# A change to a kernel

A Trainium2 kernel in raw Bass. Each change is traced through the code before it is run; then its result is given, and at the end why.

## The inputs

From the reference program:

~~~python
kernel_name = 'mk_xattn_ffn_d1_seqx_r8_817af8'
~~~

The reference program's inputs, by name, type and shape:

~~~text
x: float32 [8, 256, 128]
ctx_1024: float32 [8, 256, 128]
L0_xattn_Wi_w: float32 [8, 384]
L0_xattn_Wi_b: float32 [8]
L0_xattn_Wf_w: float32 [8, 384]
L0_xattn_Wf_b: float32 [8]
L0_xattn_gn_w: float32 [128]
L0_xattn_gn_b: float32 [128]
L0_ffn_router_w: float32 [128, 8]
L0_ffn_w1: float32 [8, 128, 128]
L0_ffn_w2: float32 [8, 128, 128]
L0_ffn_shared_gate_up: float32 [128, 256]
L0_ffn_shared_down: float32 [128, 128]
L0_ffn_shared_gate_w: float32 [128, 1]
~~~

## The kernel

This version passes the check below. Parts that the changes do not touch are left out, as marked.

~~~python
import numpy as np
from contextlib import ExitStack
import concourse.bass as bass
from concourse import mybir
B, S, D = 8, 256, 128
H, HD = 8, 16
E = 8
P = 128
C = 64
NT = B * S // P
TPB = S // P
NC = S // C
VW = HD + 1
HW = H * VW
GRP = 4
NG = NT // GRP
FIRST = (0, 2)
COUNT = (2, 6)
ROW0 = (0, 64)
BH = ROW0[1] + COUNT[1] * H
SLOTS = BH // H
LOGS = 8
EARLY = 4
QB = 4
W1P = 5
EPS = 1e-5
NEG = -1e30
NP = 3
KG = H * NP
KM = KG + NP
KE = KM + C
KR = 96
NF = B // 2
NS = E + 1
NH = E + 2
WIDE = 2 * S
K_ID = 0
K_IOTA = K_ID + P
K_ONE = K_IOTA + E
K_HALF = K_ONE + 1
K_MASK = K_HALF + TPB * H
K_COLS = K_MASK + HW
def xattn_moe(nc, x_d, ctx_d, wi_d, wf_d, bi_d, bf_d, gnw_d, gnb_d, router_d, gate_d, w1_d, w2_d, gu_d,
# ... lines 44 to 46 left out
    ALU, ACT, AX = mybir.AluOpType, mybir.ActivationFunctionType, mybir.AxisListType
    ctx = ExitStack()
    with ctx:
        def sb(name, shape, dt=f32):
            return ctx.enter_context(nc.sbuf_tensor(name, shape, dt))
        def sem(name):
            return ctx.enter_context(nc.semaphore(name))
# ... lines 54 to 95 left out
        T_EM, T_WQ, T_WK = 0, 2, 4
# ... lines 97 to 102 left out
        mr = sb("mr", [P, 2, H, S], bf16)
        qblk = sb("qblk", [P, QB, 2, H, S], f16)
        dd = sb("dd", [P, 2, TPB, H, C])
        ct = sb("ct", [P, 2, TPB, H, C])
# ... lines 107 to 139 left out
        comb = sb("comb", [P, 2, GRP, NS])
        hh = sb("hh", [P, NS, WIDE])
        ob = xs
        ident = const[:, K_ID:K_ID + P]
        iota = const[:, K_IOTA:K_IOTA + E]
        mask = const[:, K_MASK:K_MASK + HW]
        one = const[:, K_ONE:K_ONE + 1]
        neghalf = const[:, K_HALF:K_HALF + TPB * H]
        bank = [ctx.enter_context(nc.psum_tensor(f"bank{i}", [P, 512], f32)) for i in range(8)]
        pS, pP, pC, pX = bank[0], bank[1], bank[2], bank[3]
        pO, pH = bank[4:6], bank[6:8]
        pD = (pS, pP)
        def pairs_bank(b, t):
            return pH[t] if b < EARLY else pD[t]
        def scores_bank(b, t):
            return pO[0] if b < EARLY and t else pS
        QBANK = (pH[0], pO[0], pH[0], pO[0])
        CBANK = (pH[1], pO[1], pH[1], pO[1])
        ROWS = (pP, pO[0])
        FACT = (pC, pO[1])
        consts_in, gatew_in, bias_in, gn_in, ffn_in = sem("consts_in"), sem("gatew_in"), sem("bias_in"), \
            sem("gn_in"), sem("ffn_in")
        x_in = [sem(f"x_in{g}") for g in range(NG)]
        ctx_in = [sem(f"ctx_in{g}") for g in range(NG)]
        m_in, q_in = sem("m_in"), [sem(f"q_in{i}") for i in range(B // 2)]
        outer_in, w1_in, out_done = sem("outer_in"), sem("w1_in"), sem("out_done")
        g_in = [sem(f"g_in{b}") for b in range(B)]
        zeros_set, zeros_late, ones_set = sem("zeros_set"), sem("zeros_late"), sem("ones_set")
        stats1_ready, var1_ready, rstd1_ready = sem("stats1_ready"), sem("var1_ready"), sem("rstd1_ready")
        shift1_ready = [sem(f"shift1_ready{g}") for g in range(NG)]
        q_ready = [sem(f"q_ready{g}") for g in range(NG)]
        qT_done, kT_done, qT_hi, kT_hi, qT_lo, kT_lo = (sem(n) for n in (
            "qT_done", "kT_done", "qT_hi", "kT_hi", "qT_lo", "kT_lo"))
        qT_copied = sem("qT_copied")
        wgT_done, wgT_copied, wg_split = sem("wgT_done"), sem("wgT_copied"), sem("wg_split")
        gates_done, gtok_ready, gateT_done = sem("gates_done"), sem("gtok_ready"), sem("gateT_done")
        abs_ready, exp_ready, ln_ready, forget_ready = sem("abs_ready"), sem("exp_ready"), sem("ln_ready"), \
            sem("forget_ready")
        csum_ready, gg_ready, m_ready, negR_ready, md_ready = sem("csum_ready"), sem("gg_ready"), sem("m_ready"), \
            sem("negR_ready"), sem("md_ready")
        fac_ready, em_ready = sem("fac_ready"), sem("em_ready")
        gplanes_ready, mplanes_ready, pairs_done = sem("gplanes_ready"), sem("mplanes_ready"), sem("pairs_done")
        tokT_done, tok_ready = sem("tokT_done"), sem("tok_ready")
        w1_hi, w1_lo, wr_split = sem("w1_hi"), sem("w1_lo"), sem("wr_split")
        dve_chain, pool_chain = sem("dve_chain"), sem("pool_chain")
        cen_ready, vcen_done, vx_ready, kw_ready, decay_ready = sem("cen_ready"), sem("vcen_done"), sem("vx_ready"), sem("kw_ready"), \
            sem("decay_ready")
        scores_done, ct_ready = sem("scores_done"), sem("ct_ready")
        state_done, cst_ready, intra_done, inter_done = sem("state_done"), sem("cst_ready"), sem("intra_done"), \
            sem("inter_done")
# ... lines 190 to 207 left out
        def rows_of(hf):
            return slice(ROW0[hf], ROW0[hf] + COUNT[hf] * H)
        def batches_of(hf):
            return slice(FIRST[hf], FIRST[hf] + COUNT[hf])
        def slots_of(hf):
            return slice(ROW0[hf] // H, ROW0[hf] // H + COUNT[hf])
        def part(b):
            return 1 if b >= FIRST[1] else 0
        def batch_rows(b):
            a = ROW0[part(b)] + (b - FIRST[part(b)]) * H
            return slice(a, a + H)
        def wait_root(eng, b):
            if b < LOGS:
                eng.wait_ge(root_ready, b + 1)
            else:
                eng.wait_ge(rstd_ready, b - LOGS + 1)
        def tiles_of(g):
            return slice(g * GRP, (g + 1) * GRP)
        def tokens_of(g):
            return slice(g * GRP * P, (g + 1) * GRP * P)
        @block.sync
        def _(sp):
            def load_x(g):
                sp.dma_start(xs[:, tiles_of(g), :], x_v[:, tiles_of(g), :]).then_inc(x_in[g], 16)
            def load_ctx(g):
                sp.dma_start(cx[:, tiles_of(g), :], c_v[:, tiles_of(g), :]).then_inc(ctx_in[g], 16)
            def q_planes(i, part):
                if i % 2:
                    sp.wait_ge(zeros_late, QB - 1)
                else:
                    sp.wait_ge(zeros_set, 1)
                    sp.wait_ge(zeros_late, 1)
                sp.wait_ge(qT_hi, i + 1)
                sp.wait_ge(qT_lo, i + 1)
                if i >= 2:
                    sp.wait_ge(scores_done, TPB * (2 * i - 2))
                k = 2 * i % QB
                for h in range(part * H // 2, (part + 1) * H // 2):
                    r = slice(h * HD, (h + 1) * HD)
                    sp.dma_start(qblk[r, k:k + 2, :, h, :],
                                 qT2[r, 2 * i:2 * i + 2])\
                        .then_inc(q_in[i], 16)
            def m_plane(i, p):
                sp.wait_ge(mplanes_ready, NP * part(2 * i) + p + 1)
                r = slice(batch_rows(2 * i).start, batch_rows(2 * i + 1).stop)
                sp.dma_start(mr[KG + p:KG + p + 1, 0:2], pm[r, p]).then_inc(m_in, 16)
            def g_rows(b):
                sp.wait_ge(outer_in, 48)
                sp.wait_ge(gplanes_ready, part(b) + 1)
                sp.dma_start(gl[0:KG, b * S:(b + 1) * S],
                             pg[batch_rows(b)].rearrange("h p s -> h (p s)")).then_inc(g_in[b], 16)
            def m_rows(i):
                sp.wait_ge(outer_in, 48)
                if i:
                    sp.wait_ge(pairs_done, TPB * 2 * i)
                m_plane(i, 0)
                m_plane(i, 1)
            def m_row(i):
                m_plane(i, 2)
            def load_outer():
                sp.dma_start(gl[0:KR, :].bitcast(u16), gl_d).then_inc(outer_in, 16)
                for k in range(2):
                    sp.dma_start(mr[0:KR, k].rearrange("k h s -> k (h s)").bitcast(u16), mr_d).then_inc(outer_in, 16)
            def load_norm():
                sp.dma_start(gnw[:, :], gnw_d).then_inc(gn_in, 16)
                sp.dma_start(gnb[:, :], gnb_d).then_inc(gn_in, 16)
            def load_up():
                sp.dma_start(w1[:, 0:E, :], w1_d.rearrange("e d f -> d e f")).then_inc(w1_in, 16)
                sp.dma_start(w1[:, E:E + 2, :], gu_d.rearrange("d (g f) -> d g f", g=2)).then_inc(w1_in, 16)
            def load_down():
                sp.dma_start(wr[:, 0:E], router_d).then_inc(ffn_in, 16)
                sp.dma_start(wr[:, E:E + 1], gate_d).then_inc(ffn_in, 16)
                sp.dma_start(w2[:, 0:E, :], w2_d.rearrange("e f d -> f e d")).then_inc(ffn_in, 16)
                sp.dma_start(w2[:, E, :], down_d).then_inc(ffn_in, 16)
            def store(f):
                if f == NF - 1:
                    sp.wait_ge(acc_half, 1)
                    sp.dma_start(o_v[:, f * GRP:f * GRP + TPB, :], ob[:, f * GRP:f * GRP + TPB]).then_inc(out_done, 16)
                else:
                    sp.wait_ge(acc_ready, NS * (f + 1))
                    sp.dma_start(o_v[:, tiles_of(f), :], ob[:, tiles_of(f)]).then_inc(out_done, 16)
            load_x(0)
            load_ctx(0)
            load_x(1)
            load_ctx(1)
            load_x(2)
            load_ctx(2)
            load_x(3)
            load_ctx(3)
            sp.dma_start(bi[:, :], bi_d).then_inc(bias_in, 16)
            sp.dma_start(bf[:, :], bf_d).then_inc(bias_in, 16)
            load_outer()
            load_norm()
            q_planes(0, 0)
            q_planes(0, 1)
            load_down()
            load_up()
            g_rows(0)
            m_rows(0)
            g_rows(1)
            m_row(0)
            q_planes(1, 0)
            q_planes(1, 1)
            m_rows(1)
            m_row(1)
            g_rows(2)
            g_rows(3)
            g_rows(4)
            g_rows(5)
            g_rows(6)
            g_rows(7)
            q_planes(2, 0)
            q_planes(2, 1)
            m_rows(2)
            m_row(2)
            q_planes(3, 0)
            q_planes(3, 1)
            m_rows(3)
            m_row(3)
            store(0)
            store(1)
# ... lines 329 to 332 left out
        def _(pool):
            G = nc.gpsimd
            chain = [0]
            def link(ins):
                chain[0] += 1
                ins.then_inc(pool_chain, 1)
                pool.wait_ge(pool_chain, chain[0])
            def root(g):
                s = tiles_of(g)
                pool.wait_ge(consts_in, 16)
                pool.wait_ge(var1_ready, g + 1)
                G.tensor_tensor(rs1[:, s], ve1[:, s], neghalf[:, 0:GRP], ALU.pow).then_inc(rstd1_ready, 1)
            def shift(g):
                s = tiles_of(g)
                pool.wait_ge(rstd1_ready, g + 1)
                G.tensor_tensor(sh1[:, s], nm1[:, s], rs1[:, s], ALU.mult).then_inc(shift1_ready[g], 1)
            def g_planes(hf):
                r = rows_of(hf)
                link(G.memset(settled[:, :], 0.0))
                pool.wait_ge(gg_ready, hf + 1)
                link(G.tensor_copy(pg[r, 0], gg[r, :]))
                link(G.tensor_tensor(gres[r, :], gg[r, :], pg[r, 0], ALU.subtract))
                link(G.tensor_copy(pg[r, 1], gres[r, :]))
                G.tensor_tensor(pg[r, 2], gres[r, :], pg[r, 1], ALU.subtract).then_inc(gplanes_ready, 1)
                pool.wait_ge(gplanes_ready, hf + 1)
            def weighted_values(b):
                k = b % 2
                pool.wait_ge(vx_ready, b * TPB // GRP + 1)
                pool.wait_ge(tok_ready, part(b) + 1)
                if b >= 2:
                    pool.wait_ge(state_done, b - 1)
                for v in range(4):
                    a = b * TPB + (1 if v == 3 else 0)
                    G.tensor_tensor(
                        kw[:, k, v, :, 0:HD], vx[:, a, :, 0:HD],
                        tok[:, T_WK + v, b, :].rearrange("p (h o) -> p h o", o=1).to_broadcast([P, H, HD]),
                        ALU.mult)
                G.tensor_copy(kw[:, k, :, :, HD], tok[:, T_WK:T_WK + 4, b, :]).then_inc(kw_ready, 1)
            def residual_bias(b):
                pool.wait_ge(gn_in, 32)
                pool.wait_ge(x_in[b * TPB // GRP], 16)
                for t in range(b * TPB, (b + 1) * TPB):
                    ins = G.tensor_tensor(xg[:, t], xs[:, t], gnb[:, :], ALU.add)
                ins.then_inc(xg_ready, 1)
            def times_weight(b):
                k = b % 2
                pool.wait_ge(gn_in, 32)
                pool.wait_ge(y_ready, b + 1)
                if b >= 2:
                    pool.wait_ge(x2_ready, b - 1)
                G.tensor_tensor(yw[:, k].rearrange("p t (h d) -> p t h d", h=H), y[:, k, :, :, 0:HD],
                                gnw[:, :].rearrange("p (o h d) -> p o h d", o=1, h=H)
                                .to_broadcast([P, TPB, H, HD]), ALU.mult).then_inc(yw_ready, 1)
            def head_root(b):
                pool.wait_ge(ve_ready, b + 1)
                if b >= 2:
                    pool.wait_ge(x2_ready, b - 1)
                G.tensor_tensor(rstd[:, b % 2], ve[:, b % 2], neghalf, ALU.pow).then_inc(rstd_ready, 1)
            def residual(b):
# ... lines 392 to 395 left out
                link(G.tensor_tensor(yh, yh, rstd[:, k].rearrange("p (m o) -> p m o", o=1)
                                     .to_broadcast([P, TPB * H, HD]), ALU.mult))
                pool.wait_ge(xg_ready, b + 1)
                s = slice(b * TPB, (b + 1) * TPB)
                G.tensor_tensor(x2[:, s], yw[:, k], xg[:, s], ALU.add).then_inc(x2_ready, 1)
            def token_root(b):
                s = slice(b * TPB, (b + 1) * TPB)
                pool.wait_ge(ve2_ready, b + 1)
                G.tensor_tensor(rs2[:, s], ve2[:, s], neghalf[:, 0:TPB], ALU.pow).then_inc(rstd2_ready, 1)
            def token_shift(b):
                s = slice(b * TPB, (b + 1) * TPB)
                pool.wait_ge(rstd2_ready, b + 1)
                G.tensor_tensor(sh2[:, s], nm2[:, s], rs2[:, s], ALU.mult).then_inc(shift2_ready, 1)
            def w1_low(i):
                n = NH // W1P
                pool.wait_ge(w1_hi, 1)
                G.tensor_tensor(w12[:, 1, i * n:(i + 1) * n], w1[:, i * n:(i + 1) * n],
                                w12[:, 0, i * n:(i + 1) * n], ALU.subtract).then_inc(w1_lo, 1)
            def clear_planes(k):
                G.memset(qblk[:, k].rearrange("p a h s -> p (a h s)").bitcast(f32), 0.0).then_inc(zeros_late, 1)
            G.memset(vx[:, :, :, HD:VW], 1.0).then_inc(ones_set, 1)
            G.memset(wk[:, :, :], 0.0).then_inc(ones_set, 1)
            G.memset(wq[:, 0:C], 0.0).then_inc(ones_set, 1)
            G.memset(ti[0:C, 0, :, :], 0.0).then_inc(ones_set, 1)
            G.memset(gtok[:, :, :, COUNT[0]:ROW0[1] // H], 0.0).then_inc(ones_set, 1)
            clear_planes(1)
            root(0)
            shift(0)
            root(1)
            root(2)
            shift(2)
            clear_planes(2)
            clear_planes(3)
            root(3)
            g_planes(0)
            weighted_values(0)
            weighted_values(1)
            g_planes(1)
            residual_bias(0)
            w1_low(0)
            weighted_values(2)
            weighted_values(3)
            times_weight(0)
            residual_bias(1)
            w1_low(1)
            w1_low(2)
            w1_low(3)
            w1_low(4)
            residual(0)
            weighted_values(4)
# ... lines 446 to 472 left out
            times_weight(5)
            residual(5)
            times_weight(6)
            token_root(5)
            token_shift(5)
            times_weight(7)
            residual(6)
            residual(7)
            token_root(6)
            token_shift(6)
            token_root(7)
            token_shift(7)
        @block.scalar
        def _(act):
            A = nc.scalar
            def exp_table():
                A.preload_act_table_set("natural_log_exp_and_others")
            def silu_table():
                A.preload_act_table_set("silu_and_others")
            def normalise(g):
                act.wait_ge(shift1_ready[g], 1)
                for t in range(g * GRP, (g + 1) * GRP):
                    ins = A.activation(q[:, t], xs[:, t], ACT.Identity, bias=sh1[:, t:t + 1],
                                       scale=rs1[:, t:t + 1])
                ins.then_inc(q_ready[g], 1)
            def ctx_high(g):
                act.wait_ge(kT_done, g + 1)
                A.copy(kT2[:, 0, tokens_of(g)], CBANK[g][:, :]).then_inc(kT_hi, 1)
            def centred(g):
                act.wait_ge(vcen_done, g + 1)
                A.copy(vx[:, tiles_of(g), :, 0:HD].rearrange("p t h d -> p (t h) d"),
                       CBANK[g][:, :].rearrange("p (m d) -> p m d", d=HD)).then_inc(vx_ready, 1)
            def q_high(g):
                act.wait_ge(qT_done, g + 1)
                A.copy(qT2[:, 2 * g:2 * g + 2, 0, :],
                       QBANK[g][:, :].rearrange("p (b s) -> p b s", b=2)).then_inc(qT_hi, 1)
            def q_copy(g):
                act.wait_ge(qT_lo, g + 1)
                A.copy(qT[:, tokens_of(g)], QBANK[g][:, :]).then_inc(qT_copied, 1)
            def magnitude(hf):
                r = rows_of(hf)
                act.wait_ge(bias_in, 32)
                act.wait_ge(gateT_done, hf + 1)
                A.activation(absf[r, :], ROWS[hf][r, S:2 * S], ACT.Abs, bias=bf[r, :]).then_inc(abs_ready, 1)
            def softplus(hf):
                r = rows_of(hf)
                act.wait_ge(abs_ready, hf + 1)
                A.activation(ef[r, :], absf[r, :], ACT.Exp, scale=-1.0).then_inc(exp_ready, 1)
                act.wait_ge(exp_ready, hf + 1)
                A.activation(lf[r, :], ef[r, :], ACT.Ln, bias=one[r, :]).then_inc(ln_ready, 1)
            def factors(hf):
                r = rows_of(hf)
                act.wait_ge(ones_set, 4)
                act.wait_ge(negR_ready, hf + 1)
                for n in range(NC - 1):
                    A.activation(wk[r, n, 0:(n + 1) * C], gg[r, 0:(n + 1) * C], ACT.Exp,
                                 bias=negR[r, n:n + 1])
                    ins = A.activation(wq[r, (n + 1) * C:(n + 2) * C], mm[r, (n + 1) * C:(n + 2) * C],
                                       ACT.Exp, bias=mm[r, (n + 1) * C - 1:(n + 1) * C], scale=-1.0)
                ins.then_inc(fac_ready, 1)
            def floor_factor(hf):
                r = rows_of(hf)
                act.wait_ge(md_ready, hf + 1)
                A.activation(em[r, :], md[r, :], ACT.Exp, scale=-1.0).then_inc(em_ready, 1)
            def decay(b, t):
                act.wait_ge(pairs_done, TPB * b + t + 1)
                if b >= 2:
                    act.wait_ge(ct_ready, TPB * (b - 2) + t + 1)
                A.activation(dd[:, b % 2, t].rearrange("p h i -> p (h i)"), pairs_bank(b, t)[:, :], ACT.Exp)\
                    .then_inc(decay_ready, 1)
            def square(b):
                act.wait_ge(y_ready, b + 1)
                if b >= 2:
                    act.wait_ge(ve_ready, b - 1)
                A.activation(sq[:, b % 2], y[:, b % 2, :, :, 0:HD].rearrange("p t h d -> p (t h) d"),
                             ACT.Square).then_inc(sq_ready, 1)
            def head_log(b):
                act.wait_ge(ve_ready, b + 1)
                if b >= 2:
                    act.wait_ge(rough_ready, b - 1)
                A.activation(lnv[:, b % 2], ve[:, b % 2], ACT.Ln).then_inc(log_ready, 1)
            def head_exp(b):
                act.wait_ge(log_ready, b + 1)
                if b >= 2:
                    act.wait_ge(root_ready, b - 1)
                A.activation(rough[:, b % 2], lnv[:, b % 2], ACT.Exp, scale=-0.5).then_inc(rough_ready, 1)
            def normalise_again(b):
                act.wait_ge(shift2_ready, b + 1)
                for t in range(b * TPB, (b + 1) * TPB):
                    ins = A.activation(xn[:, t], x2[:, t], ACT.Identity, bias=sh2[:, t:t + 1],
                                       scale=rs2[:, t:t + 1])
                ins.then_inc(xn_ready, 1)
            def w1_high():
                act.wait_ge(w1_in, 32)
                A.copy(w12[:, 0], w1[:, :, :]).then_inc(w1_hi, 1)
            def xn_high(f):
                act.wait_ge(xnT_done, f + 1)
                if f >= 2:
                    act.wait_ge(hid_done, NH * (f - 1))
                A.copy(xnT2[:, f % 2, 0], pX[:, :]).then_inc(xnT_hi, 1)
            def router_exp(f):
                act.wait_ge(lm_ready, f + 1)
                A.activation(ex[:, :], lm[:, :], ACT.Exp).then_inc(ex_ready, 1)
            def silu(f, e):
                act.wait_ge(hid_done, NH * f + e + 1)
                if f >= 1:
                    act.wait_ge(down_done, NS * (f - 1) + e + 1)
                A.activation(hh[:, e], pH[e % 2][:, :], ACT.Silu).then_inc(silu_ready, 1)
            act.dma_start(const[:, :], const_d).then_inc(consts_in, 16)
            act.dma_start(wg[0:H, :], wi_d).then_inc(gatew_in, 16)
            act.dma_start(wg[H:2 * H, :], wf_d).then_inc(gatew_in, 16)
            exp_table()
            ctx_high(0)
            normalise(0)
            ctx_high(1)
            centred(0)
            q_high(0)
            ctx_high(2)
            q_copy(0)
            centred(1)
            normalise(2)
            q_high(1)
            ctx_high(3)
            magnitude(0)
            q_copy(1)
            softplus(0)
            q_high(2)
            centred(2)
            centred(3)
            q_high(3)
            q_copy(2)
            factors(0)
            q_copy(3)
            floor_factor(0)
            magnitude(1)
            softplus(1)
            decay(0, 0)
            decay(0, 1)
            factors(1)
            decay(1, 0)
            decay(1, 1)
            floor_factor(1)
            w1_high()
            square(0)
            decay(2, 0)
            head_log(0)
            decay(2, 1)
            head_exp(0)
            square(1)
            decay(3, 0)
            decay(3, 1)
            head_log(1)
            head_exp(1)
# ... lines 626 to 630 left out
            square(3)
            decay(4, 0)
            decay(4, 1)
            head_log(3)
            decay(5, 0)
            head_exp(3)
            xn_high(0)
            decay(5, 1)
            normalise_again(2)
            router_exp(0)
            decay(6, 0)
            silu_table()
            silu(0, 0)
            square(4)
            silu(0, 1)
            exp_table()
            decay(6, 1)
            normalise_again(3)
            decay(7, 0)
            head_log(4)
            decay(7, 1)
            xn_high(1)
            head_exp(4)
# ... lines 654 to 719 left out
        def _(pe):
            PAIR = ((0, 0), (1, 0), (0, 1))
            scored, paired, paired_late, summing = [0], [-1], [-1], [0]
            def turn_weights():
                pe.wait_ge(gatew_in, 32)
                for i in range(3):
                    ins = pe.transpose(pC[:, i * 16:(i + 1) * 16], wg[:, i * D:(i + 1) * D],
                                       ident[0:2 * H, 0:2 * H])
                ins.then_inc(wgT_done, 1)
            def turn_ctx(g):
                pe.wait_ge(ctx_in[g], 16)
                if g >= 2:
                    pe.wait_ge(vx_ready, g - 1)
                for t in range(GRP):
                    ins = pe.transpose(CBANK[g][:, t * P:(t + 1) * P], cx[:, g * GRP + t], ident)
                ins.then_inc(kT_done, 1)
            def centre(g):
                pe.wait_ge(cen_ready, 1)
                pe.wait_ge(kT_lo, g + 1)
                for t in range(GRP):
                    for u in range(2):
                        ins = pe.matmul(CBANK[g][:, t * P:(t + 1) * P],
                                        kT2[:, u, (g * GRP + t) * P:(g * GRP + t + 1) * P], cen[:, :],
                                        start=(u == 0), stop=(u == 1))
                ins.then_inc(vcen_done, 1)
            def turn_q(g):
                pe.wait_ge(q_ready[g], 1)
                if g >= 2:
                    pe.wait_ge(qT_copied, g - 1)
                for t in range(GRP):
                    ins = pe.transpose(QBANK[g][:, t * P:(t + 1) * P], q[:, g * GRP + t, :], ident)
                ins.then_inc(qT_done, 1)
            def gates(hf, g):
                pe.wait_ge(wg_split, 1)
                pe.wait_ge(qT_lo, g + 1)
                pe.wait_ge(kT_lo, g + 1)
                if hf:
                    pe.wait_ge(gtok_ready, 1)
                for t in range(g * GRP, (g + 1) * GRP):
                    c = (t - FIRST[hf] * TPB) * 2 * H
                    s = slice(t * P, (t + 1) * P)
                    h = slice(t % TPB * P, (t % TPB + 1) * P)
                    for j in range(2):
                        for i, (u, v) in enumerate(PAIR):
                            src = kT2[:, u, s] if j else qT2[:, t // TPB, u, h]
                            ins = pe.matmul(pX[:, c:c + 2 * H], src, wg2[:, v, j],
                                            start=(i + j == 0), stop=(i == 2 and j == 1))
                ins.then_inc(gates_done, 1)
            def turn_gates(hf):
                pe.wait_ge(gtok_ready, hf + 1)
                if hf:
                    pe.wait_ge(ones_set, 5)
                    pe.wait_ge(qT_copied, NG)
                for i in range(2):
                    for t in range(TPB):
                        ins = pe.transpose(ROWS[hf][0:rows_of(hf).stop, (i * TPB + t) * P:(i * TPB + t + 1) * P],
                                           gtok[:, i, t, 0:slots_of(hf).stop].rearrange("p b h -> p (b h)"),
                                           ident)
                ins.then_inc(gateT_done, 1)
            def turn_factors(hf):
                r = rows_of(hf)
                pe.wait_ge(fac_ready, hf + 1)
                pe.wait_ge(em_ready, hf + 1)
                if hf:
                    pe.wait_ge(vx_ready, NG)
                else:
                    pe.wait_ge(wgT_copied, 1)
                parts = [em[r, 0:P], em[r, P:S], wq[r, 0:P], wq[r, P:S],
                         wk[r, 0, 0:P], wk[r, 1, 0:P], wk[r, 2, 0:P], wk[r, 2, P:S]]
                for i, part in enumerate(parts):
                    ins = pe.transpose(FACT[hf][:, i * COUNT[hf] * H:(i + 1) * COUNT[hf] * H], part, ident[r, r])
                ins.then_inc(tokT_done, 1)
            def pairs(b, t):
                k = b % 2
                if t == 0:
                    pe.wait_ge(g_in[b], 16)
                    pe.wait_ge(m_in, 16 * NP * (b // 2 + 1))
                if b == 0:
                    pe.wait_ge(qT_copied, 3)
                    pe.wait_ge(vx_ready, 3)
                elif b < EARLY:
                    pe.wait_ge(decay_ready, TPB * (b - 1) + t + 1)
                elif t == 0:
                    pe.wait_ge(decay_ready, TPB * b - 1)
                    pe.wait_ge(ct_ready, scored[0])
                    paired[0] = b
                else:
                    pe.wait_ge(decay_ready, TPB * b)
                    pe.wait_ge(y_ready, summing[0])
                    paired_late[0] = b
                for half in range(2):
                    n = TPB * t + half
                    a = b * S + n * C
                    ins = pe.matmul(pairs_bank(b, t)[half * C:(half + 1) * C, :], gl[0:KE, a:a + C],
                                    mr[0:KE, k, :, n * C:(n + 1) * C], start=True, stop=True)
                ins.then_inc(pairs_done, 1)
            def scores(b, t):
                k = b % 2
                if t == 0:
                    pe.wait_ge(q_in[b // 2], 16 * H)
                if b >= EARLY:
                    pe.wait_ge(decay_ready, TPB * paired[0] + 1)
                    pe.wait_ge(ct_ready, scored[0])
                elif b:
                    pe.wait_ge(ct_ready, TPB * (b - 1) + t + 1)
                elif t:
                    pe.wait_ge(gg_ready, 2)
                scored[0] += 1
                for i, (u, v) in enumerate(PAIR):
                    for half in range(2):
                        n = TPB * t + half
                        a = b * S + n * C
                        ins = pe.matmul(scores_bank(b, t)[half * C:(half + 1) * C, :], kT2[:, u, a:a + C],
                                        qblk[:, b % QB, v, :, n * C:(n + 1) * C],
                                        start=(i == 0), stop=(i == 2))
                ins.then_inc(scores_done, 1)
            def states(b):
                k = b % 2
                pe.wait_ge(kw_ready, b + 1)
                if b:
                    pe.wait_ge(ti_ready, b)
                else:
                    pe.wait_ge(tok_ready, 1)
                pe.matmul(pC[:, 0:3 * HW], cx[:, b * TPB], kw[:, k, 0:3].rearrange("p n h v -> p (n h v)"),
                          start=True, stop=False)
                pe.matmul(pC[:, 2 * HW:3 * HW], cx[:, b * TPB + 1], kw[:, k, 3].rearrange("p h v -> p (h v)"),
                          start=False, stop=True).then_inc(state_done, 1)
# ... lines 847 to 856 left out
            def intra(b, t):
                k = b % 2
                pe.wait_ge(ct_ready, TPB * b + t + 1)
                if t == 0:
                    pe.wait_ge(vx_ready, b * TPB // GRP + 1)
                    pe.wait_ge(ones_set, 4)
                    if b == 0:
                        pe.wait_ge(gg_ready, 1)
                    if paired_late[0] >= EARLY:
                        pe.wait_ge(decay_ready, TPB * paired_late[0] + 2)
                    if b >= 1:
# ... lines 868 to 875 left out
            def xn_turn(f):
                pe.wait_ge(xn_ready, 2 * (f + 1))
                if f == 0:
                    pe.wait_ge(gtok_ready, 2)
                else:
                    pe.wait_ge(lg_ready, f)
                for t in range(GRP):
                    ins = pe.transpose(pX[:, t * P:(t + 1) * P], xn[:, f * GRP + t], ident)
                ins.then_inc(xnT_done, 1)
            def logits(f):
                pe.wait_ge(wr_split, 1)
                pe.wait_ge(xnT_lo, f + 1)
                for t in range(GRP):
                    s = slice(t * P, (t + 1) * P)
                    for i, (u, v) in enumerate(PAIR):
                        ins = pe.matmul(pX[:, t * NS:(t + 1) * NS], xnT2[:, f % 2, u, s], wr2[:, v],
                                        start=(i == 0), stop=(i == 2))
                ins.then_inc(logits_done, 1)
            def hidden(f, e):
                pe.wait_ge(xnT_lo, f + 1)
                if f == 0 and e < 2:
                    pe.wait_ge(w1_lo, W1P)
                    pe.wait_ge(decay_ready, TPB * (EARLY - 1) + e + 1)
                elif e >= 2:
                    pe.wait_ge(silu_ready, NS * f + e - 1)
                elif e == 0:
                    pe.wait_ge(silu_ready, NS * f)
                else:
                    pe.wait_ge(up_ready, f)
                for i, (u, v) in enumerate(PAIR):
                    ins = pe.matmul(pH[e % 2][:, :], w12[:, u, e], xnT2[:, f % 2, v],
                                    start=(i == 0), stop=(i == 2))
                ins.then_inc(hid_done, 1)
            def down(f, e):
                n = NS * f + e
                if e < E:
                    pe.wait_ge(silu_ready, n + 1)
                else:
                    pe.wait_ge(up_ready, f + 1)
                if n >= 2:
                    pe.wait_ge(acc_ready, n - 1)
                elif n == 0:
                    pe.wait_ge(ffn_in, 16 * 4)
                    pe.wait_ge(ct_ready, TPB * EARLY)
                else:
                    pe.wait_ge(tok_ready, 2)
                if n < NF * NS - 1:
                    for t in range(GRP):
                        ins = pe.matmul(pO[n % 2][:, t * P:(t + 1) * P], hh[:, e, t * P:(t + 1) * P], w2[:, e],
                                        start=True, stop=True)
                    ins.then_inc(down_done, 1)
                else:
                    pe.wait_ge(ct_ready, TPB * B)
                    for t in range(TPB):
                        ins = pe.matmul(pO[n % 2][:, t * P:(t + 1) * P], hh[:, e, t * P:(t + 1) * P], w2[:, e],
                                        start=True, stop=True)
                    ins.then_inc(down_half, 1)
                    for t in range(TPB, GRP):
                        ins = pe.matmul(pS[:, t * P:(t + 1) * P], hh[:, e, t * P:(t + 1) * P], w2[:, e],
                                        start=True, stop=True)
                    ins.then_inc(down_done, 1)
            pe.wait_ge(consts_in, 16)
            turn_ctx(0)
            turn_weights()
            turn_ctx(1)
            centre(0)
            turn_q(0)
            turn_ctx(2)
            centre(1)
            gates(0, 0)
            turn_q(1)
            turn_ctx(3)
            turn_gates(0)
            turn_q(2)
            gates(1, 1)
            centre(2)
            centre(3)
            turn_q(3)
            gates(1, 2)
            gates(1, 3)
            turn_gates(1)
            turn_factors(0)
            pairs(0, 0)
            pairs(0, 1)
            states(0)
            pairs(1, 0)
            pairs(1, 1)
            scores(0, 0)
            inter(0)
            scores(0, 1)
            turn_factors(1)
            states(1)
            intra(0, 0)
            scores(1, 0)
            intra(0, 1)
            scores(1, 1)
            inter(1)
            pairs(2, 0)
            pairs(2, 1)
            intra(1, 0)
# ... lines 976 to 1107 left out
        def _(dve):
            V = nc.vector
            chain = [0]
            def step(ins):
                chain[0] += 1
                ins.then_inc(dve_chain, 1)
            def settle():
                dve.wait_ge(dve_chain, chain[0])
            def link(ins):
                step(ins)
                settle()
            def over(ap, n):
                m = ap.shape[1]
                return ap.rearrange("p (m o) -> p m o", o=1).to_broadcast([ap.shape[0], m, n])
            def stats(g):
                dve.wait_ge(x_in[g], 16)
                for t in range(g * GRP, (g + 1) * GRP):
                    ins = V.bn_stats(st1[:, t], xs[:, t])
                ins.then_inc(stats1_ready, 1)
            def moments(g):
                dve.wait_ge(stats1_ready, g + 1)
                for t in range(g * GRP, (g + 1) * GRP):
                    step(V.bn_aggr(mv1[:, t], st1[:, t]))
                settle()
                s = tiles_of(g)
                V.tensor_scalar(nm1[:, s], mv1[:, s, 0], -1.0, None, ALU.mult)
                V.tensor_scalar(ve1[:, s], mv1[:, s, 1], EPS, None, ALU.add).then_inc(var1_ready, 1)
            def split_gate_weights():
                dve.wait_ge(wgT_done, 1)
                V.tensor_copy(wgT[:, :, :].rearrange("p i g -> p (i g)"), pC[:, 0:48]).then_inc(wgT_copied, 1)
                dve.wait_ge(wgT_copied, 1)
                step(V.tensor_copy(wgs[:, 0], wgT[:, 0]))
                link(V.tensor_tensor(wgs[:, 1], wgT[:, 1], wgT[:, 2], ALU.add))
                link(V.tensor_copy(wg2[:, 0], wgs[:, :, :]))
                V.tensor_tensor(wg2[:, 1], wgs[:, :, :], wg2[:, 0], ALU.subtract).then_inc(wg_split, 1)
            def ctx_low(g):
                dve.wait_ge(kT_hi, g + 1)
                V.tensor_tensor(kT2[:, 1, tokens_of(g)], CBANK[g][:, :], kT2[:, 0, tokens_of(g)], ALU.subtract)\
                    .then_inc(kT_lo, 1)
            def q_low(g):
                dve.wait_ge(qT_hi, g + 1)
                V.tensor_tensor(qT2[:, 2 * g:2 * g + 2, 1, :], QBANK[g][:, :].rearrange("p (b s) -> p b s", b=2),
                                qT2[:, 2 * g:2 * g + 2, 0, :], ALU.subtract)\
                    .then_inc(qT_lo, 1)
            def normalise(g):
                dve.wait_ge(rstd1_ready, g + 1)
                for t in range(g * GRP, (g + 1) * GRP):
                    ins = V.tensor_scalar(q[:, t], xs[:, t], mv1[:, t, 0:1], rs1[:, t:t + 1], ALU.subtract, ALU.mult)
                ins.then_inc(q_ready[g], 1)
            def centring():
                dve.wait_ge(consts_in, 16)
                V.scalar_tensor_tensor(cen[:, :].rearrange("p (h d) -> p h d", h=H),
                                       mask.rearrange("p (h v) -> p h v", h=H)[:, :, 0:HD], -(HD ** -0.5),
                                       ident.rearrange("p (h d) -> p h d", h=H), ALU.mult, ALU.add)\
                    .then_inc(cen_ready, 1)
            def gate_tokens(hf):
                dve.wait_ge(gates_done, NG if hf else 1)
                n = COUNT[hf]
                src = pX[:, 0:2 * H * n * TPB].rearrange("p (b t g h) -> p b t g h", b=n, t=TPB, g=2)
                for i in range(2):
                    for t in range(TPB):
                        ins = V.tensor_copy(gtok[:, i, t, slots_of(hf)], src[:, :, t, i, :])
                ins.then_inc(gtok_ready, 1)
            def forget(hf):
                r = rows_of(hf)
                dve.wait_ge(bias_in, 32)
                dve.wait_ge(gateT_done, hf + 1)
                dve.wait_ge(abs_ready, hf + 1)
                V.tensor_scalar(mf[r, :], ROWS[hf][r, S:2 * S], bf[r, :], 0.0, ALU.add, ALU.min)\
                    .then_inc(forget_ready, 1)
            def cumulate(hf):
                r = rows_of(hf)
                dve.wait_ge(forget_ready, hf + 1)
                dve.wait_ge(ln_ready, hf + 1)
                V.tensor_tensor_scan(csum[r, :], mf[r, :], lf[r, :], 0.0, ALU.add, ALU.subtract)\
                    .then_inc(csum_ready, 1)
            def log_gate(hf):
                r = rows_of(hf)
                dve.wait_ge(csum_ready, hf + 1)
                V.scalar_tensor_tensor(gg[r, :], ROWS[hf][r, 0:S], bi[r, :], csum[r, :], ALU.add, ALU.subtract)\
                    .then_inc(gg_ready, 1)
            def running_max(hf):
                r = rows_of(hf)
                dve.wait_ge(gg_ready, hf + 1)
                V.tensor_tensor_scan(mm[r, :], gg[r, :], gg[r, :], -3e38, ALU.max, ALU.max)\
                    .then_inc(m_ready, 1)
                dve.wait_ge(m_ready, hf + 1)
                V.tensor_scalar(negR[r, :], mm[r, C - 1::C], -1.0, None, ALU.mult).then_inc(negR_ready, 1)
            def m_high(hf):
                r = rows_of(hf)
                dve.wait_ge(m_ready, hf + 1)
                V.tensor_scalar(pm[r, 0], mm[r, :], -1.0, None, ALU.mult).then_inc(mplanes_ready, 1)
                dve.wait_ge(mplanes_ready, NP * hf + 1)
                link(V.scalar_tensor_tensor(mres[r, :], mm[r, :], -1.0, pm[r, 0], ALU.mult, ALU.subtract))
                V.tensor_copy(pm[r, 1], mres[r, :]).then_inc(mplanes_ready, 1)
            def m_low(hf):
                r = rows_of(hf)
                dve.wait_ge(mplanes_ready, NP * hf + 2)
                V.tensor_tensor(pm[r, 2], mres[r, :], pm[r, 1], ALU.subtract).then_inc(mplanes_ready, 1)
            def max_of_decay(hf):
                r = rows_of(hf)
                dve.wait_ge(m_ready, hf + 1)
                V.tensor_tensor(md[r, :], csum[r, :], mm[r, :], ALU.add).then_inc(md_ready, 1)
            def token_factors(hf):
                dve.wait_ge(tokT_done, hf + 1)
                V.tensor_copy(tok[:, :, batches_of(hf)].rearrange("p i b h -> p i (b h)"),
                              FACT[hf][:, 0:8 * COUNT[hf] * H].rearrange("p (i r) -> p i r", i=8))\
                    .then_inc(tok_ready, 1)
            def weigh_scores(b, t):
                k = b % 2
                dve.wait_ge(decay_ready, TPB * b + t + 1)
                dve.wait_ge(scores_done, TPB * b + t + 1)
                if b >= 2:
                    dve.wait_ge(intra_done, TPB * (b - 2) + t + 1)
                V.scalar_tensor_tensor(ct[:, k, t].rearrange("p h i -> p (h i)"), scores_bank(b, t)[:, :],
                                       HD ** -0.5, dd[:, k, t].rearrange("p h i -> p (h i)"),
                                       ALU.mult, ALU.mult).then_inc(ct_ready, 1)
            def masked_states(b):
                dve.wait_ge(state_done, b + 1)
                if b >= 2:
                    dve.wait_ge(inter_done, b - 1)
                V.tensor_tensor(cst[:, b % 2].rearrange("p n h v -> p n (h v)"),
                                pC[:, 0:3 * HW].rearrange("p (n m) -> p n m", n=3),
                                mask.rearrange("p (o m) -> p o m", o=1).to_broadcast([P, 3, HW]),
                                ALU.mult).then_inc(cst_ready, 1)
            def between(b):
                dve.wait_ge(tok_ready, part(b) + 1)
                dve.wait_ge(inter_done, b + 1)
                if b:
# ... lines 1237 to 1241 left out
            def sums(b):
# ... lines 1243 to 1245 left out
                if b == 0:
                    dve.wait_ge(ones_set, 4)
                if b >= 2:
                    dve.wait_ge(yw_ready, b - 1)
# ... lines 1250 to 1301 left out
            def split_router():
                dve.wait_ge(ffn_in, 16 * 4)
                link(V.tensor_copy(wr2[:, 0], wr[:, :]))
                V.tensor_tensor(wr2[:, 1], wr[:, :], wr2[:, 0], ALU.subtract).then_inc(wr_split, 1)
            def xn_low(f):
                dve.wait_ge(xnT_hi, f + 1)
                V.tensor_tensor(xnT2[:, f % 2, 1], pX[:, :], xnT2[:, f % 2, 0], ALU.subtract)\
                    .then_inc(xnT_lo, 1)
            def take_logits(f):
                dve.wait_ge(logits_done, f + 1)
                if f:
                    dve.wait_ge(chosen_ready, f)
                V.tensor_copy(lg[:, :].rearrange("p t e -> p (t e)"), pX[:, 0:GRP * NS]).then_inc(lg_ready, 1)
# ... lines 1315 to 1349 left out
            def gate_up(f):
                dve.wait_ge(silu_ready, NS * (f + 1))
                dve.wait_ge(hid_done, NH * (f + 1))
                V.tensor_tensor(hh[:, E], pH[1][:, :], hh[:, E], ALU.mult).then_inc(up_ready, 1)
            def accumulate(f, e):
                n = NS * f + e
                last = n == NF * NS - 1
                if e == 0:
                    dve.wait_ge(comb_ready, f + 1)
                else:
                    dve.wait_ge(acc_ready, n)
                if last:
                    dve.wait_ge(down_half, 1)
                else:
                    dve.wait_ge(down_done, n + 1)
                for t in range(GRP):
                    a = f * GRP + t
                    if last and t == TPB:
                        ins.then_inc(acc_half, 1)
                        dve.wait_ge(down_done, n + 1)
                    src = pS if last and t >= TPB else pO[n % 2]
                    ins = V.scalar_tensor_tensor(ob[:, a], src[:, t * P:(t + 1) * P],
                                                 comb[:, f % 2, t, e:e + 1], (ob if e else x2)[:, a],
                                                 ALU.mult, ALU.add)
                ins.then_inc(acc_ready, 1)
            V.memset(qblk[:, 0].rearrange("p a h s -> p (a h s)").bitcast(f32), 0.0).then_inc(zeros_set, 1)
            centring()
            stats(0)
            moments(0)
            stats(1)
            split_gate_weights()
            ctx_low(0)
            stats(2)
            moments(1)
            moments(2)
            ctx_low(1)
            q_low(0)
            normalise(1)
            ctx_low(2)
            stats(3)
            gate_tokens(0)
            moments(3)
            q_low(1)
            ctx_low(3)
            forget(0)
            normalise(3)
            cumulate(0)
            q_low(2)
            log_gate(0)
            running_max(0)
            q_low(3)
            m_high(0)
            gate_tokens(1)
            max_of_decay(0)
            m_low(0)
            forget(1)
            token_factors(0)
            cumulate(1)
            split_router()
            log_gate(1)
            running_max(1)
            m_high(1)
            masked_states(0)
            max_of_decay(1)
            m_low(1)
            weigh_scores(0, 0)
            between(0)
            weigh_scores(0, 1)
            token_factors(1)
            masked_states(1)
            weigh_scores(1, 0)
            sums(0)
# ... lines 1422 to 1554 left out
    one = 0x3F80
# ... lines 1556 to 1564 left out
def kernel(**inputs):
# ... lines 1566 to 1572 left out
    named = [("x", a["x"]), ("ctx", a["ctx_1024"]), ("wi", a["L0_xattn_Wi_w"]), ("wf", a["L0_xattn_Wf_w"]),
             ("bi", _np.tile(a["L0_xattn_Wi_b"], SLOTS).reshape(BH, 1)),
             ("bf", _np.tile(a["L0_xattn_Wf_b"], SLOTS).reshape(BH, 1)),
             ("gnw", _np.tile(a["L0_xattn_gn_w"], (P, 1))), ("gnb", _np.tile(a["L0_xattn_gn_b"], (P, 1))),
# ... lines 1577 to 1580 left out
    for name, v in named:
        arrays[f"in_{name}"] = v
        args.append(nc.dram_tensor(f"in_{name}", v.shape, _mybir.dt.from_np(v.dtype),
                                   kind="ExternalInput").ap())
    args.append(nc.dram_tensor("out_0", (B, S, D), _mybir.dt.float32, kind="ExternalOutput").ap())
# ... lines 1586 to 1589 left out
~~~

## The check

Each version is built for the chip and then run in the instruction-level simulator with its race detector on. The run must end, and the outputs must be finite and agree with the reference within bounds. A version can fail by a data race, a semaphore race, a deadlock, NaN or inf, wrong values, a read of memory that it has not written, or a refusal by the build. The simulator fills memory that was never written with NaN and refuses most reads of bytes that still belong to an earlier tile. The race detector takes semaphore waits and drains, with what follows from them, as order. Queue order serves between TensorE's matmuls and transposes, except in the row-tile case below; on another engine it does not order a compute instruction's write after an earlier compute instruction's read, whatever the distance. It also counts as data races, when nothing orders them, two engines on one PSUM bank and 32-partition quadrant, reads included; two matmuls from different row tiles of one tiling mode into one bank and quadrant; and two Pool instructions in which different Q7 cores both read or both write the same 16 partitions, the cores being counted from each operand's start partition. A wait on an engine's compute instruction covers its earlier compute instructions. Most reads of SBUF or PSUM bytes last written under another tensor's name are refused, padding included.

## Change 1, to the kernel above

~~~diff
--- before.py
+++ after.py
@@ -152,7 +152,7 @@
         def pairs_bank(b, t):
             return pH[t] if b < EARLY else pD[t]
         def scores_bank(b, t):
-            return pO[0] if b < EARLY and t else pS
+            return pO[1] if b < EARLY and t else pS
         QBANK = (pH[0], pO[0], pH[0], pO[0])
         CBANK = (pH[1], pO[1], pH[1], pO[1])
         ROWS = (pP, pO[0])
@@ -164,7 +164,8 @@
         m_in, q_in = sem("m_in"), [sem(f"q_in{i}") for i in range(B // 2)]
         outer_in, w1_in, out_done = sem("outer_in"), sem("w1_in"), sem("out_done")
         g_in = [sem(f"g_in{b}") for b in range(B)]
-        zeros_set, zeros_late, ones_set = sem("zeros_set"), sem("zeros_late"), sem("ones_set")
+        zeros_set, zeros_late, zeros_last, ones_set = sem("zeros_set"), sem("zeros_late"), sem("zeros_last"), \
+            sem("ones_set")
         stats1_ready, var1_ready, rstd1_ready = sem("stats1_ready"), sem("var1_ready"), sem("rstd1_ready")
         shift1_ready = [sem(f"shift1_ready{g}") for g in range(NG)]
         q_ready = [sem(f"q_ready{g}") for g in range(NG)]
@@ -233,7 +234,8 @@
                 sp.dma_start(cx[:, tiles_of(g), :], c_v[:, tiles_of(g), :]).then_inc(ctx_in[g], 16)
             def q_planes(i, part):
                 if i % 2:
-                    sp.wait_ge(zeros_late, QB - 1)
+                    sp.wait_ge(zeros_late, 2)
+                    sp.wait_ge(zeros_last, 1)
                 else:
                     sp.wait_ge(zeros_set, 1)
                     sp.wait_ge(zeros_late, 1)
@@ -300,12 +302,12 @@
             load_norm()
             q_planes(0, 0)
             q_planes(0, 1)
+            m_rows(0)
+            m_row(0)
+            g_rows(0)
+            g_rows(1)
+            load_up()
             load_down()
-            load_up()
-            g_rows(0)
-            m_rows(0)
-            g_rows(1)
-            m_row(0)
             q_planes(1, 0)
             q_planes(1, 1)
             m_rows(1)
@@ -419,14 +421,14 @@
             G.memset(ti[0:C, 0, :, :], 0.0).then_inc(ones_set, 1)
             G.memset(gtok[:, :, :, COUNT[0]:ROW0[1] // H], 0.0).then_inc(ones_set, 1)
             clear_planes(1)
+            clear_planes(2)
             root(0)
             shift(0)
             root(1)
             root(2)
             shift(2)
-            clear_planes(2)
-            clear_planes(3)
             root(3)
+            shift(3)
             g_planes(0)
             weighted_values(0)
             weighted_values(1)
@@ -485,6 +487,10 @@
         @block.scalar
         def _(act):
             A = nc.scalar
+            def clear_last_planes():
+                act.wait_ge(consts_in, 16)
+                A.activation(qblk[:, QB - 1].rearrange("p a h s -> p (a h s)").bitcast(f32),
+                             one.to_broadcast([P, 2 * H * S // 2]), ACT.Copy, scale=0.0).then_inc(zeros_last, 1)
             def exp_table():
                 A.preload_act_table_set("natural_log_exp_and_others")
             def silu_table():
@@ -582,6 +588,7 @@
             act.dma_start(wg[0:H, :], wi_d).then_inc(gatew_in, 16)
             act.dma_start(wg[H:2 * H, :], wf_d).then_inc(gatew_in, 16)
             exp_table()
+            clear_last_planes()
             ctx_high(0)
             normalise(0)
             ctx_high(1)
@@ -591,23 +598,24 @@
             q_copy(0)
             centred(1)
             normalise(2)
+            magnitude(0)
+            softplus(0)
             q_high(1)
             ctx_high(3)
-            magnitude(0)
+            normalise(3)
             q_copy(1)
-            softplus(0)
             q_high(2)
+            factors(0)
             centred(2)
-            centred(3)
+            floor_factor(0)
             q_high(3)
             q_copy(2)
-            factors(0)
+            centred(3)
             q_copy(3)
-            floor_factor(0)
+            decay(0, 0)
+            decay(0, 1)
             magnitude(1)
             softplus(1)
-            decay(0, 0)
-            decay(0, 1)
             factors(1)
             decay(1, 0)
             decay(1, 1)
@@ -782,6 +790,7 @@
                 pe.wait_ge(em_ready, hf + 1)
                 if hf:
                     pe.wait_ge(vx_ready, NG)
+                    pe.wait_ge(ct_ready, scored[0])
                 else:
                     pe.wait_ge(wgT_copied, 1)
                 parts = [em[r, 0:P], em[r, P:S], wq[r, 0:P], wq[r, P:S],
@@ -823,7 +832,9 @@
                 elif b:
                     pe.wait_ge(ct_ready, TPB * (b - 1) + t + 1)
                 elif t:
-                    pe.wait_ge(gg_ready, 2)
+                    pe.wait_ge(vx_ready, NG)
+                if t and 1 <= b < EARLY:
+                    pe.wait_ge(tok_ready, 2)
                 scored[0] += 1
                 for i, (u, v) in enumerate(PAIR):
                     for half in range(2):
@@ -916,9 +927,10 @@
                     pe.wait_ge(acc_ready, n - 1)
                 elif n == 0:
                     pe.wait_ge(ffn_in, 16 * 4)
-                    pe.wait_ge(ct_ready, TPB * EARLY)
+                    pe.wait_ge(gg_ready, 2)
                 else:
                     pe.wait_ge(tok_ready, 2)
+                    pe.wait_ge(ct_ready, TPB * EARLY)
                 if n < NF * NS - 1:
                     for t in range(GRP):
                         ins = pe.matmul(pO[n % 2][:, t * P:(t + 1) * P], hh[:, e, t * P:(t + 1) * P], w2[:, e],
@@ -943,20 +955,20 @@
             turn_ctx(2)
             centre(1)
             gates(0, 0)
+            turn_gates(0)
             turn_q(1)
             turn_ctx(3)
-            turn_gates(0)
             turn_q(2)
             gates(1, 1)
             centre(2)
+            turn_q(3)
+            turn_factors(0)
             centre(3)
-            turn_q(3)
             gates(1, 2)
             gates(1, 3)
-            turn_gates(1)
-            turn_factors(0)
             pairs(0, 0)
             pairs(0, 1)
+            turn_gates(1)
             states(0)
             pairs(1, 0)
             pairs(1, 1)
@@ -1384,26 +1396,25 @@
             moments(2)
             ctx_low(1)
             q_low(0)
+            ctx_low(2)
+            gate_tokens(0)
             normalise(1)
-            ctx_low(2)
             stats(3)
-            gate_tokens(0)
             moments(3)
-            q_low(1)
-            ctx_low(3)
             forget(0)
-            normalise(3)
             cumulate(0)
-            q_low(2)
             log_gate(0)
             running_max(0)
+            q_low(1)
+            m_high(0)
+            m_low(0)
+            max_of_decay(0)
+            q_low(2)
+            ctx_low(3)
             q_low(3)
-            m_high(0)
+            token_factors(0)
             gate_tokens(1)
-            max_of_decay(0)
-            m_low(0)
             forget(1)
-            token_factors(0)
             cumulate(1)
             split_router()
             log_gate(1)
~~~

### Trace

1. Hunks in order.
- `scores_bank`: for b < 4 and t = 1, bank 4 (`pO[0]`) becomes bank 5 (`pO[1]`).
- New semaphore `zeros_last`; odd `q_planes` waits `zeros_late` 2 plus `zeros_last` 1.
- SP: `m_rows(0)`, `m_row(0)`, `g_rows(0)`, `g_rows(1)` come before `load_up`, `load_down`.
- Pool: `clear_planes(2)` earlier, `clear_planes(3)` gone, `shift(3)` added.
- ACT: `clear_last_planes`, `normalise(3)`, reordered calls.
- PE: `turn_factors(1)` gains a `ct_ready` wait; `scores` waits `vx_ready` 4 or `tok_ready` 2; `down` n=0 waits `gg_ready` 2 and n=1 adds `ct_ready` 8; several calls move.
- DVE: reordered, `normalise(3)` gone.

2. Does bank 5 have an unordered predecessor at `scores(0, 1)`? Its earlier users are `CBANK[1]` and `CBANK[3]`. The last reader is ACT `centred(3)`, which raises `vx_ready` to 4. `ctx_low(3)` read it earlier, and `centre(3)` waits `kT_lo` 4 before overwriting it. The new `pe.wait_ge(vx_ready, NG)` closes both.

3. `FACT[1]` is also bank 5. PE runs `scores(0,0)`, `scores(0,1)`, then `turn_factors(1)`, so `scored[0]` is 2 there. `ct_ready` 2 means `weigh_scores(0,1)` has read the bank. The factor transposes come from partitions 64 to 111; the `ct_ready` wait gives completion of the scores through DVE. `scores(1,1)` waits `tok_ready` 2, after `token_factors(1)` has read. For b = 2 and 3, `ct_ready` 4 and 6 cover the previous t = 1 read.

4. Can the wait in step 3 deadlock? DVE runs `weigh_scores(0,0)`, `between(0)`, `weigh_scores(0,1)`, then `token_factors(1)`. The printed waits of `between(0)` are `tok_ready` 1 and `inter_done` 1, and `inter(0)` stands before `scores(0,1)` on PE. Nothing printed before `weigh_scores(0,1)` needs `tokT_done` 2. No cycle there. (Parts of `between`, `inter` and `intra` are left out.)

5. `down` n=0 drops `ct_ready` 8. Bank 4 now holds only `QBANK[1]`, `QBANK[3]`, `ROWS[1]` and down outputs. `turn_gates(1)` waits `qT_copied` 4. Its readers are `magnitude(1)`, `forget(1)` and `log_gate(1)`; `forget` waits `abs_ready` 2, and `log_gate(1)` is the last and raises `gg_ready` to 2. That wait orders all three. For n=1, bank 5 was last read by `weigh_scores(3,1)`, the eighth `ct_ready`; `tok_ready` 2 covers the factors. From n=2 on `acc_ready` governs.

6. Is plane 3 of `qblk` really zeroed? `one` is a `[P, 1]` view of `const`, loaded by DMA and awaited with `consts_in` 16. The broadcast has 2*8*256//2 = 2048 elements; the plane is 4096 f16, or 2048 fp32, so shapes agree. ScalarE computes func(scale*in+bias), per the Trainium skill's ScalarE page, and 0.0*1.0 through Copy gives 0. Operands are SBUF fp32. Writer and readers use the name `qblk`. `q_planes(1)` writes planes 2 and 3 after `zeros_late` 2 (`clear_planes(1)`, `clear_planes(2)`) and `zeros_last` 1. `q_planes(0)` needs plane 0 from `zeros_set` and plane 1 from `zeros_late` 1, the first Pool clear. Closed by those waits.

7. `normalise(3)` on ACT reads `sh1`, `rs1`, `xs`. `shift(3)` waits `rstd1_ready` 4, `root(3)` waits `var1_ready` 4, and DVE `nm1` precedes `ve1` under the same increment. `q_ready[3]` is still raised once. A later write to `xs` as `ob` is on DVE, which has waited `qT_hi` 4; `q_high(3)` follows `turn_q(3)`, which waited `q_ready[3]`, so that read is ordered.

8. Early cross-engine order. PE: `turn_ctx(2)` needs `vx_ready` 1, `centre(1)` `kT_lo` 2, `gates(0,0)` `qT_lo` 1, `turn_gates(0)` `gtok_ready` 1. DVE reaches `gate_tokens(0)` after `ctx_low(2)`, needing `ctx_high(2)`, which ACT issues after `q_high(0)`. None of these needs PE beyond `gates(0,0)`. ACT `magnitude(0)` then needs `gateT_done` 1, given. `turn_q(1)` needs DVE `normalise(1)`, which follows `gate_tokens(0)`. `moments(3)` lies before `forget(0)`, so Pool's `root(3)` and `shift(3)` proceed.

9. Middle order. `q_low(1)` needs `q_high(1)`, which ACT issues after `softplus(0)`; `cumulate(0)` needs that same `softplus(0)`. `turn_q(2)` needs `qT_copied` 1, and `turn_q(3)` needs 2, from `q_copy(1)`. `q_low(2)` needs `q_high(2)`, after ACT's `normalise(3)` and `q_copy(1)`. `centre(2)` needs only `kT_lo` 3, so `centred(2)` passes. `turn_factors(0)` needs `factors(0)` and `floor_factor(0)`; `max_of_decay(0)` precedes `q_low(2)` on DVE. `centre(3)` needs `ctx_low(3)`, placed before `q_low(3)`; `q_low(3)` needs `q_high(3)`, after `turn_q(3)`. `token_factors(0)` then finds `tokT_done` 1. All advance.

10. `pairs(0,*)` before `turn_gates(1)`: `decay(0,*)` now precedes `magnitude(1)` on ACT, matching PE. `pairs` needs `m_in` 48 and `g_in[0]` 16, whose producers are part-0 work only: `mplanes_ready` 1 to 3 and `gplanes_ready` 1. Banks 6 and 7 are free at `qT_copied` 3 and `vx_ready` 3. `pairs(1,*)` needs `decay_ready` 1 and 2, also available.

11. SP: `split_router` waits `ffn_in` 64 ahead of `log_gate(1)`. Everything ahead of `load_down` on SP is part-0 work, so that load is reached before `gg_ready` 2 is required. `m_plane` targets rows of `mr` after `outer_in` 48, with the three planes for i=0 alone counting to 48; i=1 waits `pairs_done` 4. The three DMAs cannot be confused with later ones before that.

12. Other banks: `turn_gates(0)` is the first use of `pP`, and `magnitude(0)`, `forget(0)`, `log_gate(0)` read it in sequence through `abs_ready` and `csum_ready`. `pC` takes factors after `wgT_copied` and states after `tok_ready` 1. `pX` columns are reused after `gtok_ready` 1, and `gate_tokens(1)` waits four `gates_done`.

13. No fault was found in the printed lines. The riskiest new access is the factor transpose into bank 5 between two score groups, closed by `pe.wait_ge(ct_ready, scored[0])` and the `tok_ready` 2 wait in `scores`. The residual doubt is in hidden lines of `inter` and `intra`. The forecast is a pass.

Verdict before the run: it passes the check (chance of passing: 86 in 100).

### Result

The version passed the check. It also gave the right result on a Trainium2 chip.

## Why change 1 passed

A near version failed with a data race:

~~~text
PsumBankConflict: PSUM bank conflict (core 0): PE WRITE(bank5) and the earlier DVE READ(bank5) both use PSUM bank 5, partitions 0-31, and nothing orders them: the earlier instruction is DVE instruction #96 and engine PE is only synchronized with DVE instructions through #95.
Prior Instruction I-2300 : DVE TensorCopy wait:S[tokT_done]>=2 out=[dt.float32@tok_set+16:[[512, 128], [64, 8], [1, 48]]] in=[dt.float32@bank5_set:[[512, 128], [1, 384]]]  update:S[tok_ready]++1
[cut]
~~~

From that version to this one:

~~~diff
--- before.py
+++ after.py
@@ -834,5 +834,5 @@
                 elif t:
                     pe.wait_ge(vx_ready, NG)
-                if t and 2 <= b < EARLY:
+                if t and 1 <= b < EARLY:
                     pe.wait_ge(tok_ready, 2)
                 scored[0] += 1
~~~

Moving the t = 1 scores of b < 4 to `pO[1]` puts them in bank 5, which is also `FACT[1]`. PE queues `scores(0, 1)`, `turn_factors(1)`, then `scores(1, 1)`; DVE queues `weigh_scores(0, 1)`, then `token_factors(1)`. The weak place is `scores(1, 1)`. Its older wait, `pe.wait_ge(ct_ready, TPB * (b - 1) + t + 1)`, asks for 2, which `weigh_scores(0, 1)` supplies before `token_factors(1)` reads the factors. Nothing else printed for that call names the later read.

The added `pe.wait_ge(tok_ready, 2)`, guarded by `1 <= b < EARLY`, closes this. The near version began the guard at 2, so b = 1 skipped the wait. Its message shows the outcome: DVE instruction #96, a TensorCopy of 8 x 48 = 384 columns from bank5 that raises `tok_ready`, which is `token_factors(1)`, with PE synchronized only through #95. The PE writer is not named; it is likely `scores(1, 1)`.

The rule comes from the check and the message: two engines on one PSUM bank and quadrant need an order. The Trainium skill's PSUM page has the same rule. Elsewhere on bank 5, `vx_ready` 4 covers `centred(3)`, and the wait on `scored[0]` = 2 covers `turn_factors(1)`.

The trace in hindsight. The forecast was right. Step 3 decided it, naming "`scores(1,1)` waits `tok_ready` 2, after `token_factors(1)` has read".

Step 9 is false in "`centre(2)` needs only `kT_lo` 3": it also waits `cen_ready` 1, met since `centre(0)`. Step 11 is false in "Everything ahead of `load_down` on SP is part-0 work": `load_x(1)` to `load_x(3)`, the context loads and `load_up` stand there too, but the printed loads carry no waits. Neither touches the outcome.

Step 4 leaned on `between`, `inter` and `intra`, partly left out; the pass settles that no deadlock or bank conflict arose there in the simulated run.

To carry over. When scores move to a PSUM bank that also holds transposed factors, check for the first later write that its wait reaches the factor copy itself, not merely the DVE read queued before it; test the guard at its lowest index.
